# A change to a kernel

A Trainium2 kernel in Tile. Each change is traced through the code before it is run; then its result is given, and at the end why.

## The inputs

From the reference program:

~~~python
kernel_name = 'mk_flamingo_gated_d4_seqx_r4_a2a067'
~~~

The reference program's inputs, by name, type and shape:

~~~text
x: float32 [16, 128, 256]
ctx_1024: float32 [16, 128, 256]
fside_Bx1xSxS2_0: float32 [16, 1, 128, 128]
mask_BxSxS2_bk0: bool [16, 128, 128]
mask_BxS2_bk0: bool [16, 128]
g_xattn: float32 [4]
g_ffn: float32 [4]
L0_xattn_Wq: float32 [256, 256]
L0_xattn_bq: float32 [256]
L0_xattn_Wk: float32 [256, 256]
L0_xattn_bk: float32 [256]
L0_xattn_Wv: float32 [256, 256]
L0_xattn_bv: float32 [256]
L0_xattn_Wo: float32 [256, 256]
L0_xattn_bo: float32 [256]
L0_ffn_router_w: float32 [8, 256]
L0_ffn_gate_w: float32 [8, 704, 256]
L0_ffn_up_w: float32 [8, 704, 256]
L0_ffn_down_w: float32 [8, 256, 704]
L1_xattn_Wq: float32 [256, 256]
L1_xattn_bq: float32 [256]
L1_xattn_Wk: float32 [256, 256]
L1_xattn_bk: float32 [256]
L1_xattn_Wv: float32 [256, 256]
L1_xattn_bv: float32 [256]
L1_xattn_Wout: float32 [256, 256]
L1_xattn_bout: float32 [256]
L1_ffn_gate_w: float32 [8, 256]
L1_ffn_gate_bias: float32 [8]
L1_ffn_w1: float32 [8, 512, 256]
L1_ffn_w2: float32 [8, 256, 512]
L1_ffn_w3: float32 [8, 512, 256]
L1_ffn_sw1: float32 [512, 256]
L1_ffn_sw2: float32 [256, 512]
L1_ffn_sw3: float32 [512, 256]
L2_xattn_Wq: float32 [256, 256]
L2_xattn_bq: float32 [256]
L2_xattn_Wk: float32 [256, 256]
L2_xattn_bk: float32 [256]
L2_xattn_Wv: float32 [256, 256]
L2_xattn_bv: float32 [256]
L2_xattn_Wo: float32 [256, 256]
L2_xattn_bo: float32 [256]
L2_ffn_phi_w: float32 [2048, 256]
L2_ffn_phi_b: float32 [2048]
L2_ffn_expert_w: float32 [64, 256, 256]
L2_ffn_expert_b: float32 [64, 256]
L3_xattn_W_Q: float32 [256, 1024]
L3_xattn_W_K: float32 [256, 1024]
L3_xattn_W_V: float32 [256, 1024]
L3_xattn_W_O: float32 [1024, 256]
L3_ffn_Wq: float32 [256, 512]
L3_ffn_bq: float32 [512]
L3_ffn_bn_gamma: float32 [64]
L3_ffn_bn_beta: float32 [64]
L3_ffn_sub_key0: float32 [32, 32]
L3_ffn_sub_key1: float32 [32, 32]
L3_ffn_expert_down: float32 [256, 256]
L3_ffn_expert_up: float32 [256, 256]
~~~

## The kernel

This version passes the check below. Parts that the changes do not touch are left out, as marked.

~~~python
from contextlib import ExitStack
import numpy as np
import concourse.bacc as bacc
import concourse.bass as bass
import concourse.tile as tile
from concourse import mybir
from concourse._compat import with_exitstack
from concourse.bass_utils import run_bass_kernel_spmd
from concourse.masks import make_identity
F32 = mybir.dt.float32
I32 = mybir.dt.int32
BF16 = mybir.dt.bfloat16
# ... lines 13 to 15 left out
P = 128
B, S, D = 16, 128, 256
NH = 16
NG, GT = 4, 512
ENGINES = {mybir.EngineType.PE, mybir.EngineType.Activation, mybir.EngineType.DVE, mybir.EngineType.Pool}
# ... lines 21 to 23 left out
WSLOT = 4352
NBLK0 = B * S // P + 7
NBLK1 = 2 * B * S // P + 7
FEW0 = B * S // P + 4
FEW1 = 2 * B * S // P + 4
@with_exitstack
def flamingo_gated(ctx: ExitStack, tc: tile.TileContext, a, out):
    nc = tc.nc
    const = ctx.enter_context(tc.tile_pool(name="const", bufs=1))
    resid = ctx.enter_context(tc.tile_pool(name="resid", bufs=1))
    xtp = ctx.enter_context(tc.tile_pool(name="xtp", bufs=4))
    wp = ctx.enter_context(tc.tile_pool(name="wp", bufs=4))
    small = ctx.enter_context(tc.tile_pool(name="small", bufs=6))
    row = ctx.enter_context(tc.tile_pool(name="row", bufs=4))
    psum = ctx.enter_context(tc.tile_pool(name="psum", bufs=8, space=bass.MemoryType.PSUM))
    def bank(name):
        return psum.tile([P, 512], F32, tag="ps", name=name)
# ... lines 41 to 43 left out
    def load_x(b):
        nc.sync.dma_start(out=xb[b], in_=a["x"][b])
    gates = const.tile([P, 8], F32, name="gates")
    def load_gates():
        nc.sync.dma_start(out=gates[:, 0:4], in_=broadcast(a["g_xattn"], 4))
        nc.sync.dma_start(out=gates[:, 4:8], in_=broadcast(a["g_ffn"], 4))
        nc.scalar.activation(gates, gates, AF.Tanh)
    def gate_x(layer):
        return gates[:, layer : layer + 1]
    def gate_f(layer):
        return gates[:, 4 + layer : 5 + layer]
    ident = const.tile([P, P], F32, name="ident")
    make_identity(nc, ident)
    nhalf = const.tile([P, 1], F32, name="nhalf")
    nc.gpsimd.memset(nhalf, -0.5)
    ones = const.tile([P, P], F32, name="ones")
    nc.gpsimd.memset(ones, 1.0)
    before = const.tile([P, P], F32, name="before")
    nc.gpsimd.affine_select(
        out=before, in_=ones, compare_op=ALU.is_gt, fill=0.0, base=0, pattern=[[1, P]], channel_multiplier=-1
    )
    def counting(n, step, name):
        i = const.tile([P, n], I32, name=f"{name}i")
        nc.gpsimd.iota(i, pattern=[[step, n]], base=0, channel_multiplier=0)
        f = const.tile([P, n], F32, name=name)
        nc.vector.tensor_copy(f, i)
# ... lines 70 to 75 stand in the diff
    part = const.tile([P, 1], F32, name="part")
    nc.vector.tensor_copy(part, parti)
    pari = const.tile([P, 1], I32, name="pari")
# ... lines 79 to 81 left out
    nc.vector.tensor_scalar(parity[:, 0:1], parity[:, 1:2], -1.0, 1.0, ALU.mult, ALU.add)
    part1 = const.tile([P, 1], F32, name="part1")
    nc.vector.tensor_scalar(part1, part, 1.0, None, ALU.add)
# ... lines 85 to 88 left out
    normed = [tc.dram_tile([B * S, D], F32, name=f"normed{i}") for i in range(2)]
    spill = tc.dram_tile([B, P, 2048], F32, name="spill")
    results = [tc.dram_tile([(2 * B + n) * S, D], F32, name=f"results{i}") for i, n in enumerate((NBLK0, NBLK1))]
    def load_slot(src, cols, name, queue=nc.sync):
        t = wp.tile([P, WSLOT], F32, tag="w", name=name)
        queue.dma_start(out=t[:, 0:cols], in_=src)
        return t
    ctxp = ctx.enter_context(tc.tile_pool(name="ctxp", bufs=4))
    ctxT = {}
    def load_context(g):
        t = ctxp.tile([P, 2, GT], F32, tag="ctxT", name="ctxT")
        nc.sync.dma_start(out=t, in_=a["ctxT"][:, :, g * GT : (g + 1) * GT])
        ctxT[g] = t
    aw = {}
    def load_attention(layer, between=None):
# ... lines 104 to 114 stand in the diff
        for i in range(2):
# ... lines 116 to 125 stand in the diff
        nc.sync.dma_start(out=tgbo, in_=broadcast(a[f"bo{layer}"], D))
        if between is not None:
            between()
        for i, r, part in blocks:
            nc.sync.dma_start(
                out=wo[r], in_=part[:, 2560:3584].rearrange("p (c i m) -> p c i m", c=2, i=2)[:, :, i, :]
            )
        packed = {}
        for n, at in ((1, 3600), (0, 1024)):
# ... lines 135 to 141 left out
        nc.vector.tensor_scalar(bq, bqk[:, 0, :], 0.25, None, ALU.mult)
        nc.vector.tensor_scalar(tgbo, tgbo, gate_x(layer), None, ALU.mult)
        aw[layer] = dict(
            wq=packed[0], wk=packed[1], wv=t[:, 2048:2560].rearrange("p (c m) -> p c m", c=2), wo=wo,
# ... lines 146 to 156 stand in the diff
    def rsqrt(dst, src, eps):
        n = src.shape[-1]
        ve = small.tile([P, n], F32, tag=f"ve{n}", name="ve")
        nc.gpsimd.tensor_scalar(ve, src, eps, 1.0, ALU.add, ALU.mult)
        nc.gpsimd.tensor_tensor(dst, ve, nhalf.to_broadcast([P, n]), ALU.pow)
    def mean_rstd(src, eps=1e-5):
        st = small.tile([P, 6], F32, tag="st", name="st")
        nc.vector.bn_stats(out=st, in_=src)
# ... lines 165 to 169 left out
    def transposed(src, dst):
        pt = bank("pt")
        for c in range(2):
            nc.tensor.transpose(pt[:, c * P : (c + 1) * P], src[:, c * P : (c + 1) * P], ident)
        nc.scalar.copy(dst, pt[:, 0:256].rearrange("p (c t) -> p c t", c=2))
    class Norm:
        def __init__(self, into, keep=None, store=None):
            self.into, self.keep, self.store = into, keep, store
            self.known, self.rows, self.turned = {}, {}, {}
        def stats(self, b):
            self.known[b] = mean_rstd(xb[b])
        def apply(self, b):
            mv, rs = self.known.pop(b)
            xn = self.keep[b] if self.keep is not None else row.tile([P, D], F32, tag="xn", name="xn")
            nc.vector.tensor_scalar(xn, xb[b], mv[:, 0:1], rs, ALU.subtract, ALU.mult)
            if self.store is not None:
                nc.sync.dma_start(out=self.store[b * S : (b + 1) * S, :], in_=xn)
            self.rows[b] = xn
        def turn(self, b):
            transposed(self.rows.pop(b), self.into(b))
        def turn_to(self, b, ps):
            xn = self.rows.pop(b)
            for c in range(2):
                nc.tensor.transpose(ps[:, c * P : (c + 1) * P], xn[:, c * P : (c + 1) * P], ident)
            self.turned[b] = ps
        def take(self, b):
            nc.scalar.copy(self.into(b), self.turned.pop(b).rearrange("p (c t) -> p c t", c=2))
        def whole(self, b):
            self.stats(b)
            self.apply(b)
            self.turn(b)
    def in_groups(tiles, n, make):
        def into(b):
# ... lines 203 to 206 left out
    def add_gated(b, ps, gate):
        nc.vector.scalar_tensor_tensor(xb[b], ps, gate, xb[b], ALU.mult, ALU.add)
    def pipeline(n, *stages):
        for t in range(n + len(stages) - 1):
            for k, stage in enumerate(stages):
                if 0 <= t - k < n:
                    stage(t - k)
    def xattn64(layer, wqk, wvo, bias, after=()):
        G = 2
# ... lines 216 to 219 left out
        with ExitStack() as es:
            gp = es.enter_context(tc.tile_pool(name=f"qkv{layer}", bufs=2))
# ... lines 222 to 253 left out
            norm = Norm(in_groups(xnTs, G, lambda: gp.tile([P, 2, gt], F32, tag="xqT", name="xqT"))).whole
            def scores(b, half):
# ... lines 256 to 267 left out
                add, tiles = probs[b]
# ... lines 269 to 307 left out
            def output(b):
                oT = oTs.pop(b)
                po = bank("po")
                for k in range(8):
                    nc.tensor.matmul(po[:, 0:D], lhsT=oT[:, k, :], rhs=wo[:, k, :], start=(k == 0), stop=(k == 7))
                add_gated(b, po[:, 0:D], gate_x(layer))
            for t in range(B + 7 + len(after)):
                for half in range(2):
# ... lines 316 to 325 left out
                    if half == 0 and t < B:
                        norm(t)
# ... lines 328 to 330 left out
                    normalise(t - 4)
                if 0 <= t - 6 < B:
                    output(t - 6)
# ... lines 334 to 340 stand in the diff
        after, logits, take_logits, choose = after
        with ExitStack() as es:
            gp = es.enter_context(tc.tile_pool(name=f"qkv{layer}", bufs=2))
            ap = es.enter_context(tc.tile_pool(name=f"att{layer}", bufs=2))
            wq, wk, wo, bq, bk, tgbo = (w[k] for k in ("wq", "wk", "wo", "bq", "bk", "tgbo"))
            vbuf = []
            for n in range(3):
                v = gp.tile([P, 8, 48], F32, tag=f"v{n}", name="v", bufs=1)
                nc.gpsimd.memset(v[:, :, 16:32], 0.0)
                vbuf.append(v)
            kTs, qTs, xnTs, scored, probs, sums, heads, outs = {}, {}, {}, {}, {}, {}, {}, {}
            projected = {}
            raws = {}
            def keys(g):
                raws[g] = xtp.tile([P, 2, GT], F32, tag="xnT", name="kraw")
                for c in range(2):
# ... lines 357 to 361 left out
                    nc.scalar.activation(raws[g][:, c, :], pk, AF.Identity, bias=bk[:, c : c + 1])
# ... lines 363 to 407 left out
            def fetch(b):
                src, picks, _ = joining
# ... lines 410 to 415 left out
            def join(b):
# ... lines 417 to 420 left out
            norm = Norm(in_groups(xnTs, G, lambda: gp.tile([P, 2, gt], F32, tag="xqT", name="xqT")))
# ... lines 422 to 451 left out
            def exps(b, js):
                tiles, mx = scored[b]
                if js[0] == 0:
                    sums[b] = small.tile([P, NH], F32, tag="sums", name="sums", bufs=3)
# ... lines 456 to 507 left out
            def add(b):
# ... lines 509 to 511 left out
            if bias is not None:
                bias_load, mask, make = bias
# ... lines 514 to 517 left out
            def turn_norm(b):
                turning[b] = bank("pt")
                norm.turn_to(b, turning[b][:, 0:256])
            def turn_after(b):
                ps = turning.pop(b + 7, None)
                if ps is None:
                    ps = bank("pt")
                after.turn_to(b, ps[:, 256:512])
            sign = 1.0 if bias is None else -1.0
            if joining is not None:
                for b in range(3):
                    fetch(b)
            else:
                join = None
            def part(stage, *args):
                return lambda b: stage(b, *args)
            if bias is None:
                stages = (
                    (4, part(exps, (0,))),
                    (3, value_rows),
                    (1, norm.take),
# ... lines 539 to 546 stand in the diff
                    (5, turn),
                    (5, part(take_turned, nc.vector.tensor_copy, (0, 2))),
                    (0, norm.apply),
                    (7, after.apply),
                    (0, output_bias),
                    (None, mask_keys),
                    (9, choose),
                    (8, logits),
                    (6, output),
                    (8, take_logits),
                    (4, normalise),
                    (6, add),
                    (5, part(take_turned, nc.scalar.copy, (1, 3))),
                    (None, part(project, True)),
                    (3, scores),
                    (3, part(maxima, range(4))),
# ... lines 563 to 568 stand in the diff
                    (1, bias_load),
                    (2, bias_mask),
                    (3, scores),
                    (4, part(exps, (0,))),
                    (1, norm.take),
                    (8, after.take),
# ... lines 575 to 582 stand in the diff
                    (None, project),
                    (0, norm.apply),
                    (7, after.apply),
                    (0, output_bias),
                    (None, mask_keys),
                    (3, part(maxima, (0, 1, 2))),
                    (5, turn),
                    (8, logits),
                    (6, output),
                    (4, normalise),
                    (3, part(maxima, (3,))),
                    (3, take_values),
                    (6, add),
                    (5, part(take_turned, nc.scalar.copy, range(4))),
                    (None, part(project, True)),
                    (8, take_logits),
# ... lines 599 to 610 stand in the diff
        xnT = {}
        return Norm(in_groups(xnT, 4, lambda: xtp.tile([P, 2, GT], F32, tag="xnT", name="xnT")), keep), xnT
    def pick_mask(pool, vals, best, k, mask):
# ... lines 614 to 618 left out
        nc.vector.tensor_scalar(mask, rep[:, 0:8], FOUND, None, ALU.is_equal)
    class Routing:
        def __init__(self, layer, pool, npicks, nblk, wr):
            self.layer, self.pool, self.nblk, self.wr = layer, pool, nblk, wr
            self.masks = [pool.tile([P, B, 8], F32, tag=f"mask{i}", name=f"mask{i}") for i in range(npicks)]
            self.all = self.masks[0]
            if npicks > 1:
                self.all = pool.tile([P, B, 8], F32, name="maskall")
            self.cum = pool.tile([P, B + 1, 8], F32, name="cum")
            nc.gpsimd.memset(self.cum[:, 0, :], 0.0)
        def logits(self, b, xT):
# ... lines 630 to 633 left out
        def choose(self, b, vals):
            best = self.pool.tile([P, 8], F32, tag="best", name="best", bufs=2)
            nc.vector.max(out=best, in_=vals)
            pick_mask(self.pool, vals, best, 1, self.masks[0][:, b, :])
# ... lines 638 to 648 stand in the diff
            nc.tensor.matmul(
                rank[:, 0 : B * 8], lhsT=before, rhs=self.all.rearrange("p b e -> p (b e)"), start=True, stop=False
            )
            nc.tensor.matmul(
# ... lines 653 to 658 stand in the diff
                t = pool.tile([P, 16], F32, tag=f"ends{i}", name=f"ends{i}")
                nc.gpsimd.memset(t[:, 0:8], 0.0)
                ends.append(t)
            nc.vector.tensor_tensor(
                over, pn[:, 0:8].unsqueeze(2).to_broadcast([P, 8, 16]),
                steps.unsqueeze(1).to_broadcast([P, 8, 16]), ALU.is_gt,
            )
            nc.vector.tensor_reduce(ends[0][:, 8:16], over, AX.X, ALU.add)
            for i in range(3):
                nc.vector.tensor_tensor(
                    ends[i + 1][:, 8:16], ends[i][:, 8:16], ends[i][:, 8 - (1 << i) : 16 - (1 << i)], ALU.add
                )
            end = ends[3]
            place = pool.tile([P, B, 8], F32, name="place")
            nc.vector.scalar_tensor_tensor(
                place, end[:, 7:15].unsqueeze(1).to_broadcast([P, B, 8]), float(P),
                rank[:, 0 : B * 8].rearrange("p (b e) -> p b e", e=8), ALU.mult, ALU.add,
            )
            n = len(self.masks)
            at = pool.tile([P, n, B], F32, name="at")
# ... lines 679 to 692 left out
            inblk = pool.tile([P, n * B, nblk], F32, name="inblk")
            nc.vector.tensor_tensor(
                inblk, blk.unsqueeze(2).to_broadcast([P, n * B, nblk]),
                count[:, 0:nblk].unsqueeze(1).to_broadcast([P, n * B, nblk]), ALU.is_equal,
            )
            high = pool.tile([P, n * B, nblk], BF16, name="high")
            nc.vector.tensor_tensor(
                high, inblk, tiles[:, 0 : n * B].unsqueeze(2).to_broadcast([P, n * B, nblk]), ALU.mult
            )
            low = pool.tile([P, n * B, nblk], BF16, name="low")
            nc.vector.tensor_scalar(low, inblk, part1, None, ALU.mult)
            found = bank("found")
            for i in range(n * B):
                hot = pool.tile([P, P], BF16, tag="hot", name="hot", bufs=4)
                nc.vector.tensor_scalar(hot, count, row[:, i : i + 1], None, ALU.is_equal)
                for k, t in enumerate((high, low)):
                    nc.tensor.matmul(
# ... lines 710 to 715 stand in the diff
            nc.vector.tensor_scalar(self.source, tok, B * S - 1, None, ALU.bitwise_and)
            idle = pool.tile([P, nblk], F32, name="idle")
            nc.vector.scalar_tensor_tensor(idle, found[:, 0:nblk], 0.0, spare[:, 0:nblk], ALU.is_equal, ALU.mult)
            self.target = self.pool.tile([P, nblk], I32, name="target")
            nc.vector.tensor_tensor(self.target, tok, idle, ALU.add)
            past = pool.tile([P, nblk, 8], F32, name="past")
            nc.vector.tensor_tensor(
                past, end[:, 8:16].unsqueeze(1).to_broadcast([P, nblk, 8]),
                count[:, 0:nblk].unsqueeze(2).to_broadcast([P, nblk, 8]), ALU.is_le,
# ... lines 725 to 736 stand in the diff
        table = src.rearrange("e p c -> (e p) c")
        cuts = [(i0, min(256, inter - i0)) for i0 in range(0, inter, 256)]
        with ExitStack() as es:
            mp = es.enter_context(tc.tile_pool(name=f"moe{layer}", bufs=2))
            weights, again, tokens, hidden, hiddenT = {}, {}, {}, {}, {}
            def fetch(out, of, rows, j):
                nc.gpsimd.indirect_dma_start(
                    out=out, out_offset=None, in_=of,
                    in_offset=bass.IndirectOffsetOnAxis(ap=rows[:, j : j + 1], axis=0),
                )
            def load(j):
                load_weights(j)
                load_tokens(j)
            def load_weights(j):
                w = again.get(j)
                if w is None:
                    w = wp.tile([P, WSLOT], F32, tag="w", name=f"we{layer}")
# ... lines 754 to 760 stand in the diff
                xT = mp.tile([P, 2, P], F32, tag="xT", name="xT")
                transposed(tokens[j], xT)
                tokens[j] = xT
            def gate_up(j, cut):
                i0, m = cut
                wgu = weights[j][:, 0 : 4 * inter].rearrange("p (g c i) -> p c g i", g=2, c=2)
                if i0 == 0:
                    hidden[j] = mp.tile([P, inter], F32, tag="h", name="h")
                pg = bank("pg")
                for k in range(2):
                    nc.tensor.matmul(
                        pg[:, 0 : 2 * m].rearrange("p (g i) -> p g i", g=2), lhsT=tokens[j][:, k, :],
                        rhs=wgu[:, k, :, i0 : i0 + m], start=(k == 0), stop=(k == 1),
                    )
                sg = mp.tile([P, 256], F32, tag="sg", name="sg", bufs=3)
                nc.scalar.activation(sg[:, 0:m], pg[:, 0:m], AF.Silu)
                nc.vector.tensor_tensor(hidden[j][:, i0 : i0 + m], sg[:, 0:m], pg[:, m : 2 * m], ALU.mult)
            def turn_hidden(j):
                h = hidden.pop(j)
                hT = mp.tile([P, nic, P], F32, tag="hT", name="hT")
                for c0 in range(0, nic, 4):
# ... lines 782 to 788 left out
                    full = min(n, inter // P - c0)
                    nc.scalar.copy(hT[:, c0 : c0 + full, :], pt[:, 0 : full * P].rearrange("p (c t) -> p c t", c=full))
                    if full < n:
                        nc.vector.tensor_copy(hT[0:m, c0 + full, :], pt[0:m, full * P : n * P])
                hiddenT[j] = hT
            def down(j):
                wd = weights.pop(j)[:, 4 * inter : width].rearrange("p (c d) -> p c d", c=nic)
                hT = hiddenT.pop(j)
                pd = bank("pd")
                for ic in range(nic):
                    m = min(P, inter - ic * P)
                    nc.tensor.matmul(
                        pd[:, 0:D], lhsT=hT[0:m, ic, :], rhs=wd[0:m, ic, :], start=(ic == 0), stop=(ic == nic - 1)
                    )
                y = mp.tile([P, D], F32, tag="y", name="y", bufs=3)
                nc.vector.tensor_copy(y, pd[:, 0:D])
                i = nc.gpsimd.indirect_dma_start(
                    out=results[layer], in_=y, in_offset=None,
                    out_offset=bass.IndirectOffsetOnAxis(ap=routing.target[:, j : j + 1], axis=0),
# ... lines 808 to 816 stand in the diff
                    if first <= t - 1 < last:
# ... lines 818 to 878 stand in the diff
            nc.sync.dma_start(out=wr, in_=a["rw0"])
            routing = Routing(0, rp, 1, NBLK0, wr)
            vals = [rp.tile([P, 16], F32, tag=f"lg{i}", name=f"lg{i}") for i in range(2)]
# ... lines 882 to 884 left out
            def into(b):
                turned[b] = rp.tile([P, 2, P], F32, tag="rT", name="rT", bufs=2)
                return turned[b]
            products = {}
            def logits(b):
# ... lines 890 to 900 stand in the diff
            wr = rp.tile([P, 2, 8], F32, name="wr1")
            nc.sync.dma_start(out=wr, in_=a["rw1"])
            gb = rp.tile([P, 8], F32, name="gb1")
            nc.sync.dma_start(out=gb, in_=broadcast(a["gb1"], 8))
            routing = Routing(1, rp, 2, NBLK1, wr)
            weights = [const.tile([P, B], F32, tag=f"wt{i}", name=f"wt{i}") for i in range(2)]
            xnT = {}
            into = in_groups(xnT, 4, lambda: xtp.tile([P, 2, GT], F32, tag="xnT", name="xnT"))
# ... lines 909 to 911 left out
            for i in range(2):
                t = rp.tile([P, 4, 8], F32, tag=f"top{i}", name=f"top{i}")
                nc.gpsimd.memset(t, SENT)
                tops.append(t)
# ... lines 916 to 918 left out
            def logits(b):
                products[b] = routing.logits(b, xnT[b // 4][:, :, b % 4 * S : (b % 4 + 1) * S])
            def take_logits(b):
                pr = products.pop(b)
                red = small.tile([P, 1], F32, tag="red1", name="red")
                nc.vector.tensor_reduce(red, pr, AX.X, ALU.max, negate=True)
# ... lines 925 to 932 stand in the diff
                    nc.vector.tensor_tensor(vals[:, :, 0:8], lg[:, g, :], gb.unsqueeze(1).to_broadcast([P, 4, 8]), ALU.add)
                    best = rp.tile([P, 4, 8], F32, tag="best4", name="best4")
                    for i in range(4):
                        nc.vector.max(out=best[:, i, :], in_=vals[:, i, :])
                    for k, t in enumerate(tops):
                        nc.vector.tensor_copy(t[:, :, 0 : k + 1], best[:, :, 0 : k + 1])
                elif b >= 4 and part == 1:
                    g = slice(g.start - 4, g.start)
                    for t, mask in zip(tops, (routing.masks[0], routing.all)):
                        rep = rp.tile([P, 4, 16], F32, tag="rep4", name="rep4", bufs=2)
                        for i in range(4):
                            nc.vector.match_replace(
                                out=rep[:, i, :], in_to_replace=t[:, i, :], in_values=vals[:, i, :], imm_value=FOUND
                            )
                        nc.vector.tensor_scalar(mask[:, g, :], rep[:, :, 0:8], FOUND, None, ALU.is_equal)
                elif b >= 4 and part == 2:
                    g = slice(g.start - 4, g.start)
                    first, both = routing.masks[0][:, g, :], routing.all[:, g, :]
                    nc.vector.tensor_tensor(routing.masks[1][:, g, :], both, first, ALU.subtract)
                    for i in range(g.start, g.stop):
                        routing.count(i)
                    for t, m in zip(weights, routing.masks):
                        own = rp.tile([P, 4, 8], F32, tag="own4", name="own4")
                        nc.vector.tensor_tensor(own, lg[:, g, :], m[:, g, :], ALU.mult)
                        nc.vector.tensor_reduce(t[:, g], own, AX.X, ALU.add)
# ... lines 958 to 969 stand in the diff
            kept = es.enter_context(ExitStack())
            kp = kept.enter_context(tc.tile_pool(name="keep", bufs=1))
            keep = [kp.tile([P, D], F32, tag=f"k{b}", name=f"k{b}") for b in range(B)]
            norm, xnT = norm_stage(keep)
            attention2((norm, None, None, None), joining)
            yp = es.enter_context(tc.tile_pool(name="soft", bufs=1))
            pb = yp.tile([P, 2048], F32, name="phib")
            nc.sync.dma_start(out=pb, in_=broadcast(a["phib"], 2048))
            phi = load_slot(a["phi"], 4096, "phi")[:, 0:4096].rearrange("p (c n) -> p c n", c=2)
            yt = [yp.tile([P, 2, D], F32, tag=f"yt{c}", name=f"yt{c}") for c in range(8)]
            for c in range(8):
                for i in range(2):
                    e0 = 8 * c + 4 * i
                    nc.sync.dma_start(
                        out=yt[c][:, i, :], in_=a["eb2"][e0 : e0 + 4].unsqueeze(1).to_broadcast([4, 32, D])
# ... lines 985 to 987 left out
            def load_experts(n):
                ews[n] = load_slot(a["ew2"][n], 4096, f"ew{n}")[:, 0:4096].rearrange("p (e c d) -> p e c d", e=8, c=2)
# ... lines 990 to 1046 left out
                    t = xtp.tile([P, 2, GT], F32, tag="xnT", name="cwe").rearrange("p c t -> p (c t)")
# ... lines 1048 to 1065 left out
            def combine_exp(b, q):
                part = logits_of(b, q * 512, 512)
# ... lines 1068 to 1168 left out
            with tc.tile_pool(name="comb", bufs=3) as cp:
# ... lines 1170 to 1210 left out
    def attention_ffn3():
        norm, xnT = norm_stage()
        attention3(after=[norm.whole])
        with ExitStack() as es:
            kp = es.enter_context(tc.tile_pool(name="pk", bufs=1))
            pp = es.enter_context(tc.tile_pool(name="pw", bufs=2))
            wt = load_slot(a["w3"], 2048, "w3", nc.gpsimd)
            wq = wt[:, 0:1024].rearrange("p (c m) -> p c m", c=2)
            wd = wt[:, 1024:1536].rearrange("p (c m) -> p c m", c=2)
# ... lines 1220 to 1255 left out
            stats = kp.tile([P, 4, NG, 6], F32, name="stats")
# ... lines 1257 to 1328 left out
            def products(b):
                qn = squares.pop(b)[:, 1]
                ps = bank("ps")
# ... lines 1332 to 1355 left out
            def weigh(b):
# ... lines 1357 to 1368 left out
                rest = pp.tile([P, 1], F32, tag="rest", name="rest", bufs=3)
# ... lines 1370 to 1378 left out
            def mix(b):
                pr, rest = picked.pop(b)
                we = bank("we")
# ... lines 1382 to 1388 left out
            def weight(b):
                ew = pp.tile([P, D], F32, tag="ew", name="ew")
                nc.vector.tensor_tensor(ew, eh[b], summed.pop(b)[:, 0:D], ALU.mult)
                mixed[b] = ew
            def turn(b):
                turned[b] = pp.tile([P, 2, P], F32, tag="eT", name="eT")
                transposed(mixed.pop(b), turned[b])
            def project(b):
                eT = turned.pop(b)
                outs[b] = bank("po")
                for k in range(2):
                    nc.tensor.matmul(outs[b][:, 0:D], lhsT=eT[:, k, :], rhs=wu[:, k, :], start=(k == 0), stop=(k == 1))
            def leave(b):
                add_gated(b, outs.pop(b)[:, 0:D], gate_f(3))
# ... lines 1403 to 1407 left out
            with tc.manual_schedule(engines=ENGINES):
                for t in range(B + 7):
# ... lines 1410 to 1416 stand in the diff
            def load(b):
                m = rp.tile([P, S], a["mask"].dtype, tag="m", name="m")
                nc.sync.dma_start(out=m, in_=a["mask"][b])
                r = rp.tile([P, S], F32, tag="r", name="r")
                nc.sync.dma_start(out=r, in_=a["rel"][b])
                loaded[b] = m, r
            def mask(b):
                mf = rp.tile([P, S], F32, tag="mf", name="mf")
                nc.gpsimd.tensor_scalar(mf, loaded[b][0], -1.0, HUGE, ALU.add, ALU.mult)
                return mf
            def make(b, mf):
                r = loaded.pop(b)[1]
                f = rp.tile([P, 1], F32, tag="f", name="f")
                nc.vector.tensor_reduce(f, mf, AX.X, ALU.max)
# ... lines 1431 to 1437 stand in the diff
        with tc.tile_pool(name="kpm", bufs=1) as rp:
            m = rp.tile([P, B, S], a["mask_k"].dtype, name="mk")
            nc.sync.dma_start(out=m, in_=a["mask_k"].unsqueeze(0).to_broadcast([P, B, S]))
            def bias(b):
                mf = rp.tile([P, S], F32, tag="mf", name="mf", bufs=2)
                nc.vector.tensor_scalar(mf, m[:, b, :], -HUGE, None, ALU.mult)
                return mf
            xattn64(3, wa, wb, bias, after)
    def attention0(after):
        xattn16(0, after=after)
    def attention2(after, joining):
        load_attention(2)
        xattn16(2, after=after, joining=joining)
    attention_ffn2(attention_ffn1(attention_ffn0()))
    attention_ffn3()
def _rows(w, c):
    n = w.shape[-1]
    return w.reshape(*w.shape[:-2], c, P, n).swapaxes(-3, -2).reshape(*w.shape[:-2], P, c * n)
def _head_slots(w):
    o = np.zeros((*w.shape[:-1], NH, 32), w.dtype)
    o[..., 0:16] = w.reshape(*w.shape[:-1], NH, 16)
# ... lines 1459 to 1467 left out
def _experts(gate, up, down):
    inter = gate.shape[1]
    nic = -(-inter // P)
# ... lines 1471 to 1473 left out
def layout(i):
# ... lines 1475 to 1477 left out
    shared = [np.concatenate([i[f"L1_ffn_{w}"], i[f"L1_ffn_s{w}"][None]]) for w in ("w1", "w3", "w2")]
    arrays = dict(
# ... lines 1480 to 1484 left out
        mask=i["mask_BxSxS2_bk0"],
# ... lines 1486 to 1490 left out
        we0=_experts(i["L0_ffn_gate_w"], i["L0_ffn_up_w"], i["L0_ffn_down_w"]),
# ... lines 1492 to 1496 left out
        we1=_experts(*shared),
# ... lines 1498 to 1531 left out
~~~

## The check

Each version is built for the chip and then run in the instruction-level simulator with its race detector on. The run must end, and the outputs must be finite and agree with the reference within bounds. A version can fail by a data race, a semaphore race, a deadlock, NaN or inf, wrong values, a read of memory that it has not written, or a refusal by the build. The simulator fills memory that was never written with NaN and refuses most reads of bytes that still belong to an earlier tile. Tile gives a tile its slot at its first write; tiles of one tag take their slots in the order in which the code first writes them, while other ready work may be reordered; a deadlock over slots is found when the kernel is built. The race detector takes semaphore waits and drains, with what follows from them, as order. Queue order serves between TensorE's matmuls and transposes, except in the row-tile case below; on another engine it does not order a compute instruction's write after an earlier compute instruction's read, whatever the distance. It also counts as data races, when nothing orders them, two engines on one PSUM bank and 32-partition quadrant, reads included; two matmuls from different row tiles of one tiling mode into one bank and quadrant; and two Pool instructions in which different Q7 cores both read or both write the same 16 partitions, the cores being counted from each operand's start partition. A wait on an engine's compute instruction covers its earlier compute instructions. Most reads of SBUF or PSUM bytes last written under another tensor's name are refused, padding included.

## Change 1, to the kernel above

~~~diff
--- before.py
+++ after.py
@@ -70,6 +70,7 @@
         return f
     count = counting(P, 1, "count")
     steps = counting(16, P, "steps")
+    nc.vector.memset(steps[:, 0:1], -1.0)
     tiles = counting(2 * B, P, "tiles")
     parti = const.tile([P, 1], I32, name="parti")
     nc.gpsimd.iota(parti, pattern=[[0, 1]], base=0, channel_multiplier=1)
@@ -104,11 +105,6 @@
         t = wp.tile([P, WSLOT], F32, tag="w", name=f"aw{layer}")
         src = a[f"aw{layer}"]
         nc.sync.dma_start(out=t[:, 1024:2048], in_=src[:, 1024:2048])
-        if between is not None:
-            load_context(0)
-            for b in range(2):
-                load_x(b)
-            load_gates()
         bqk = t[:, 3328:3332].rearrange("p (n c) -> p n c", n=2)
         wo = t[:, 2560:3072].rearrange("p (c m) -> p c m", c=2)
         blocks = []
@@ -116,10 +112,20 @@
             for j in range(4):
                 blocks.append((i, slice(64 * i + 16 * j, 64 * i + 16 * (j + 1)), src[32 * j : 32 * j + 16, :]))
         for i, r, part in blocks:
-            nc.sync.dma_start(
+            (nc.sync if between is None else nc.scalar).dma_start(
                 out=bqk[r], in_=part[:, 3584:3592].rearrange("p (n c i) -> p n c i", n=2, c=2)[:, :, :, i]
             )
+        if between is not None:
+            load_context(0)
+            for b in range(2):
+                load_x(b)
+            load_context(1)
+            load_gates()
         nc.sync.dma_start(out=t[:, 0:1024], in_=src[:, 0:1024])
+        if between is not None:
+            for b in range(2, 4):
+                load_x(b)
+            load_context(2)
         nc.sync.dma_start(out=t[:, 2048:2560], in_=src[:, 2048:2560])
         nc.sync.dma_start(out=t[:, 3340:3596], in_=broadcast(a[f"bv{layer}"], D))
         tgbo = t[:, 3072:3328]
@@ -146,11 +152,10 @@
             bq=bq, bk=bqk[:, 1, :], bv=t[:, 3340:3596], tgbo=tgbo,
         )
     def load_others():
-        for b in range(2, 10):
+        for b in range(4, 10):
             load_x(b)
-            if b % 2:
-                if b // 2 < NG:
-                    load_context(b // 2)
+            if b == 5:
+                load_context(3)
     load_attention(0, load_others)
     for b in range(10, B):
         load_x(b)
@@ -334,7 +339,7 @@
                 for k, stage in enumerate(after):
                     if 0 <= t - 7 - k < B:
                         stage(t - 7 - k)
-    def xattn16(layer, bias=None, after=None, joining=None):
+    def xattn16(layer, bias=None, after=None, joining=None, draining=None):
         w = aw[layer]
         G = 2
         gt = G * S
@@ -539,8 +544,8 @@
                     (8, after.take),
                     (6, take_heads),
                     (4, part(exps, (1, 2, 3))),
-                    (0, join),
-                    (0, norm.stats),
+                    (-1, join),
+                    (-1, norm.stats),
                     (7, after.stats),
                     (None, project),
                     (3, take_values),
@@ -563,6 +568,7 @@
                     (0, turn_norm),
                     (7, turn_after),
                     (5, values),
+                    (None, draining),
                 )
             else:
                 stages = (
@@ -575,8 +581,8 @@
                     (6, take_heads),
                     (4, part(exps, (1, 2, 3))),
                     (7, after.stats),
-                    (0, join),
-                    (0, norm.stats),
+                    (-1, join),
+                    (-1, norm.stats),
                     (9, choose),
                     (2, bias_make),
                     (3, value_rows),
@@ -599,12 +605,14 @@
                     (0, turn_norm),
                     (7, turn_after),
                     (5, values),
+                    (None, draining),
                 )
             with tc.manual_schedule(engines=ENGINES):
                 for t in range(-1, B + 11):
                     for lag, stage in stages:
                         if lag is None:
-                            stage(t)
+                            if stage is not None:
+                                stage(t)
                         elif stage is not None and 0 <= t - lag < B + (2 if stage == choose and layer == 1 else 0):
                             stage(t - lag)
     def norm_stage(keep=None):
@@ -638,11 +646,14 @@
             self.count(b)
         def count(self, b):
             nc.vector.tensor_tensor(self.cum[:, b + 1, :], self.cum[:, b, :], self.all[:, b, :], ALU.add)
-        def solve(self):
+        def solve(self, fillers=None):
             nblk, cum = self.nblk, self.cum
             with tc.tile_pool(name=f"solve{self.layer}", bufs=1) as pool:
-                self.fill(pool, nblk, cum)
-        def fill(self, pool, nblk, cum):
+                with tc.manual_schedule(engines=ENGINES):
+                    nc.scalar.activation(pool.tile([P, 1], F32, name="warm"), nhalf, AF.Silu)
+                    self.fill(pool, nblk, cum, fillers or [lambda: None] * 4)
+        def fill(self, pool, nblk, cum, fillers):
+            fillers[0]()
             pn = bank("pn")
             nc.tensor.matmul(pn[:, 0:8], lhsT=ones, rhs=cum[:, B, :], start=True, stop=True)
             rank = bank("rank")
@@ -653,6 +664,7 @@
                 rank[:, 0 : B * 8], lhsT=ones, rhs=cum[:, 0:B, :].rearrange("p b e -> p (b e)"),
                 start=False, stop=True,
             )
+            fillers[1]()
             over = pool.tile([P, 8, 16], F32, name="over")
             ends = []
             for i in range(4):
@@ -710,6 +722,7 @@
                         found[:, 0:nblk], lhsT=hot, rhs=t[:, i, :],
                         start=(i == 0 and k == 0), stop=(i == n * B - 1 and k == 1),
                     )
+            fillers[2]()
             tok = pool.tile([P, nblk], I32, name="tok")
             nc.vector.tensor_scalar(tok, found[:, 0:nblk], -1.0, None, ALU.add)
             self.source = self.pool.tile([P, nblk], I32, name="source")
@@ -725,12 +738,13 @@
             )
             expert = pool.tile([P, nblk], F32, name="expert")
             nc.vector.tensor_reduce(expert, past, AX.X, ALU.add)
-            nc.vector.tensor_scalar(expert, expert, 7.0, float(P), ALU.min, ALU.mult)
+            nc.gpsimd.tensor_scalar(expert, expert, 7.0, float(P), ALU.min, ALU.mult)
             self.rows = self.pool.tile([P, nblk], I32, name="rows")
-            nc.vector.tensor_scalar(self.rows, expert, part, None, ALU.add)
+            nc.gpsimd.tensor_scalar(self.rows, expert, part, 1.0, ALU.add, ALU.mult)
             self.used = self.pool.tile([P, 1], I32, name="used")
-            nc.vector.tensor_copy(self.used, end[:, 15:16])
-    def sorted_experts(routing, src, inter, few, lead=None):
+            nc.gpsimd.tensor_copy(self.used, end[:, 15:16])
+            fillers[3]()
+    def sorted_experts(routing, src, inter, few, first, lead=None, last=None):
         layer, nblk = routing.layer, routing.nblk
         nic = (inter + P - 1) // P
         width = 4 * inter + nic * D
@@ -754,7 +768,7 @@
                 fetch(w[:, 0:width], table, routing.rows, j)
                 weights[j] = w
             def load_tokens(j):
-                xr = mp.tile([P, D], F32, tag="xr", name="xr", bufs=5)
+                xr = routing.pool.tile([P, D], F32, tag="xr", name="xr", bufs=6)
                 fetch(xr, normed[layer], routing.source, j)
                 tokens[j] = xr
             def turn_tokens(j):
@@ -808,9 +822,9 @@
                 )
                 tc.declare_no_dep(i.ins, group=f"results{layer}", reason="each row of results is written once")
                 tc.add_to_no_dep_group(f"results{layer}", i.ins)
-            def blocks(first, last, ahead):
+            def blocks(first, last):
                 for t in range(first - 1, last + 1):
-                    if ahead == 3 and first + 3 <= t + 3 < last:
+                    if first + 3 <= t + 3 < last:
                         load(t + 3)
                     if first <= t < last:
                         gate_up(t, cuts[0])
@@ -818,61 +832,81 @@
                         turn_hidden(t - 1)
                     if first <= t + 1 < last:
                         turn_tokens(t + 1)
+                    if t < first and behind is not None:
+                        behind()
+                        load(2)
                     if first <= t < last:
                         for cut in cuts[1:]:
                             gate_up(t, cut)
                     if first <= t - 1 < last:
                         down(t - 1)
-                    if ahead < 3 and first + 2 <= t + 1 < last:
-                        load_weights(t + 1)
-            for j in range(2):
-                load(j)
+            weights[0] = first
+            with tc.manual_schedule(engines=ENGINES):
+                load_tokens(0)
+                load_weights(1)
+                load_tokens(1)
+                one = wp.tile([P, WSLOT], F32, tag="w", name=f"we{layer}")
+                for j in range(few, nblk):
+                    again[j] = one
+                if last is None:
+                    load(2)
             if lead is not None:
                 lead()
             used = nc.values_load(
                 routing.used[0:1, 0:1], min_val=1, max_val=nblk,
                 skip_runtime_bounds_check_because="it only steers the branch",
             )
+            behind = None
             with tc.If(used > few):
                 for j in range(few, nblk):
-                    load_tokens(j)
-                for j in range(few, few + 2):
-                    load_weights(j)
-                for j in range(few, nblk - 2):
-                    again[j + 2] = weights[few + (j - few) % 2]
-                blocks(few, nblk, 2)
-            load(2)
-            blocks(0, few, 3)
-    def shared_expert(t, inter, xnT, gate):
-        nic = inter // P
-        wgu = t[:, 0 : 4 * inter].rearrange("p (g c i) -> p g c i", g=2, c=2)
-        wd = t[:, 4 * inter : 4 * inter + nic * D].rearrange("p (c d) -> p c d", c=nic)
-        with tc.tile_pool(name="shared", bufs=2) as mp:
-            hTs = {}
-            def gate_up(g):
-                hTs[g] = mp.tile([P, nic, GT], F32, tag="hT", name="hT")
-                for ic in range(nic):
-                    ps = [bank("pg"), bank("pu")]
-                    for i in range(2):
-                        for k in range(2):
-                            nc.tensor.matmul(
-                                ps[i], lhsT=wgu[:, i, k, ic * P : (ic + 1) * P], rhs=xnT[g][:, k, :],
-                                start=(k == 0), stop=(k == 1),
-                            )
-                    sg = mp.tile([P, GT], F32, tag="sg", name="sg", bufs=3)
-                    nc.scalar.activation(sg, ps[0], AF.Silu)
-                    nc.vector.tensor_tensor(hTs[g][:, ic, :], sg, ps[1], ALU.mult)
-            def down(g):
-                hT = hTs.pop(g)
-                for i in range(4):
-                    pd = bank("pd")
-                    for ic in range(nic):
-                        nc.tensor.matmul(
-                            pd[:, 0:D], lhsT=hT[:, ic, i * S : (i + 1) * S], rhs=wd[:, ic, :],
-                            start=(ic == 0), stop=(ic == nic - 1),
-                        )
-                    add_gated(4 * g + i, pd[:, 0:D], gate)
-            pipeline(NG, gate_up, down)
+                    load(j)
+                    blocks(j, j + 1)
+            behind = last
+            blocks(0, few)
+    class Shared:
+        def __init__(self, t, inter, xnT, gate):
+            self.pool, self.xnT, self.gate = None, xnT, gate
+            self.nic = inter // P
+            self.wgu = t[:, 0 : 4 * inter].rearrange("p (g c i) -> p g c i", g=2, c=2)
+            self.wd = t[:, 4 * inter : 4 * inter + self.nic * D].rearrange("p (c d) -> p c d", c=self.nic)
+            self.hTs, self.sums, self.gated = {}, {}, {}
+        def product(self, g, ic, i):
+            ps = self.sums[g, ic, i] = bank("pgu")
+            for k in range(2):
+                nc.tensor.matmul(
+                    ps, lhsT=self.wgu[:, i, k, ic * P : (ic + 1) * P], rhs=self.xnT[g][:, k, :],
+                    start=(k == 0), stop=(k == 1),
+                )
+        def bend(self, g, ic):
+            sg = self.gated[g, ic] = self.pool.tile([P, GT], F32, tag="sg", name="sg", bufs=3)
+            nc.scalar.activation(sg, self.sums.pop((g, ic, 0)), AF.Silu)
+        def hide(self, g, ic):
+            if ic == 0:
+                self.hTs[g] = self.pool.tile([P, self.nic, GT], F32, tag="hT", name="hT")
+            nc.vector.tensor_tensor(
+                self.hTs[g][:, ic, :], self.gated.pop((g, ic)), self.sums.pop((g, ic, 1)), ALU.mult
+            )
+        def gate_up(self, g, first=0):
+            for ic in range(first, self.nic):
+                for i in range(2):
+                    self.product(g, ic, i)
+                self.bend(g, ic)
+                self.hide(g, ic)
+        def down(self, g):
+            hT = self.hTs.pop(g)
+            for i in range(4):
+                pd = bank("pd")
+                for ic in range(self.nic):
+                    nc.tensor.matmul(
+                        pd[:, 0:D], lhsT=hT[:, ic, i * S : (i + 1) * S], rhs=self.wd[:, ic, :],
+                        start=(ic == 0), stop=(ic == self.nic - 1),
+                    )
+                add_gated(4 * g + i, pd[:, 0:D], self.gate)
+        def rest(self, done):
+            self.gate_up(0, done)
+            for g in range(1, NG):
+                self.gate_up(g)
+                self.down(g - 1)
     def attention_ffn0():
         with tc.tile_pool(name="r0", bufs=1) as rp:
             wr = rp.tile([P, 2, 8], F32, name="wr0")
@@ -890,11 +924,14 @@
                 products[b] = routing.logits(b, turned.pop(b))
             def take_logits(b):
                 nc.vector.tensor_copy(vals[b % 2][:, 0:8], products.pop(b))
+            first = []
             def choose(b):
+                if b == 4:
+                    first.append(load_slot(a["we0"][0], a["we0"].shape[2], "we0"))
                 routing.choose(b, vals[b % 2])
             attention0((Norm(into, store=normed[0]), logits, take_logits, choose))
             routing.solve()
-            sorted_experts(routing, a["we0"], 704, FEW0)
+            sorted_experts(routing, a["we0"], 704, FEW0, first[0])
         return results[0], 1, lambda i, b: gate_f(0)
     def attention_ffn1(joining):
         with tc.tile_pool(name="r1", bufs=1) as rp:
@@ -925,8 +962,11 @@
                 nc.scalar.activation(lg[:, b, :], pr, AF.Exp, bias=red, accum_out=tot[:, b : b + 1])
             def wide(t):
                 return t.unsqueeze(2).to_broadcast([P, 4, 8])
+            ready = []
             def choose(b):
                 part, g = (b + 1) % 4, slice(b // 4 * 4, b // 4 * 4 + 4)
+                if b in (4, 6):
+                    ready.append(load_slot(a["we1"][8 if b == 4 else 0], 3072, "ws"))
                 if part == 0:
                     nc.vector.reciprocal(tot[:, g], tot[:, g])
                     nc.vector.tensor_tensor(lg[:, g, :], lg[:, g, :], wide(tot[:, g]), ALU.mult)
@@ -958,12 +998,35 @@
                     if g.stop == B:
                         for t in weights:
                             nc.vector.tensor_scalar(t, t, gate_f(1), None, ALU.mult)
-            attention1((Norm(into, store=normed[1]), logits, take_logits, choose), joining)
-            ws = load_slot(a["we1"][8], 3072, "ws")
-            routing.solve()
-            def shared():
-                shared_expert(ws, 512, xnT, gate_f(1))
-            sorted_experts(routing, a["we1"][0:8], 512, FEW1, shared)
+            with ExitStack() as es:
+                shared = []
+                def draining(t):
+                    if B + 5 <= t < B + 7:
+                        shared[0].product(0, 0, t - B - 5)
+                def open_shared(b):
+                    if b == 8:
+                        shared.append(Shared(ready[0], 512, xnT, gate_f(1)))
+                    choose(b)
+                attention1((Norm(into, store=normed[1]), logits, take_logits, open_shared), joining, draining)
+                sh = shared[0]
+                sh.pool = es.enter_context(tc.tile_pool(name="shared", bufs=2))
+                def gap0():
+                    for i in range(2):
+                        sh.product(0, 1, i)
+                    for ic in range(2):
+                        sh.bend(0, ic)
+                def gap1():
+                    sh.hide(0, 0)
+                    for i in range(2):
+                        sh.product(0, 2, i)
+                    sh.bend(0, 2)
+                def gap3():
+                    for ic in (1, 2):
+                        sh.hide(0, ic)
+                routing.solve((gap0, gap1, lambda: None, gap3))
+                sorted_experts(
+                    routing, a["we1"][0:8], 512, FEW1, ready[1], lambda: sh.rest(3), lambda: sh.down(NG - 1)
+                )
         return results[1], 2, lambda i, b: weights[i][:, b : b + 1]
     def attention_ffn2(joining):
         with ExitStack() as es:
@@ -1410,7 +1473,7 @@
                     for lag, stage in stages:
                         if 0 <= t - lag < B:
                             stage(t - lag)
-    def attention1(after, joining):
+    def attention1(after, joining, draining):
         load_attention(1)
         with tc.tile_pool(name="rel", bufs=3) as rp:
             loaded = {}
@@ -1431,7 +1494,7 @@
                 nc.vector.tensor_scalar(f, f, -1.0, None, ALU.is_ge)
                 nc.vector.scalar_tensor_tensor(r, r, 0.25, mf, ALU.mult, ALU.add)
                 return r, f
-            xattn16(1, (load, mask, make), after, joining)
+            xattn16(1, (load, mask, make), after, joining, draining)
     def attention3(after):
         wa = load_slot(a["wqk3"], 4096, "wqk3", nc.gpsimd)
         wb = load_slot(a["wvo3"], 4096, "wvo3", nc.gpsimd)
~~~

### Trace

1. Hunks in order.
- H1: `memset(steps[:, 0:1], -1.0)` on const tile `steps`.
- H2, H3, H4: layer-0 loads reordered; `bqk` DMAs go to the scalar queue when `between` is set; `load_others` covers x 4..9 and context 3.
- H5 to H9: `xattn16` gains `draining`; `join` and `norm.stats` move from lag 0 to -1; a None stage is skipped.
- H10 to H12: `solve` runs under `manual_schedule`, with a `warm` Silu and four fillers.
- H13: `expert`, `rows`, `used` move to GpSimd.
- H14: tag `xr` moves to `routing.pool`, bufs 6.
- H15, H16: block 0 uses preloaded `first`; new tile `one` of tag `w` serves blocks `few..nblk-1` in the `If`; class `Shared` (banks `pgu`, `pd`; tags `sg`, `hT`).
- H17 to H19: `choose` preloads `w` tiles; two `pgu` banks are opened in attention 1; gaps fill `solve`.
- H20, H21: `draining` passed through.

2. H1. `steps` was 0,128,...,1920 and is now -1,128,... `over` is `pn > steps`, so an expert with 0 tokens now counts 1 block; counts from 1 up are unchanged. Block total: sum of ceil(n/128) over 8 experts. Layer 0 has 2048 tokens: with k empty experts the total is at most 16+(8-k-1)+k = 23 = `NBLK0`. Layer 1 gives 32+7 = 39 = `NBLK1`. Expert 0 always owns block 0, so `weights[0] = first` with `a["we0"][0]` and `a["we1"][0]` is the right table row. An all-idle block writes through `spare` targets, whose definition is left out.

3. H2 to H4. x 0,1 then 2,3 then 4..9 then 10..15; contexts 0,1,2,3: every index is loaded once. `tgbo` is scaled by `gate_x` after `load_gates` in code order. Tile tracks DMA completion on the scalar queue as on sync.

4. Lag -1. The loop starts at t=-1, so `t - lag` = 0 at the first trip; b=15 runs at t=14. `norm.stats(b)` at t=b-1 precedes `norm.apply(b)` at t=b. `join` stands before `stats` in both lists. `fetch(0..2)` is issued before the loop, so `join(0)` has its source. The `small` tags `mv` and `rs` have 6 slots; their tiles now live one trip longer, beside `after.stats` at lag 7: about three live tiles. The body of `join` is left out.

5. H13. `expert`, `part`, `end = ends[3]`, `rows`, `used` are all SBUF tiles, so GpSimd touches no PSUM. The values are integers up to 7·128+127 = 1023, exact in fp32. Consecutive Pool instructions on `expert` use all 128 partitions from partition 0, so each Q7 core reads its own 16.

6. Tag `w`, 4 slots, layer 0. `first` is written at `choose(4)`, t=13; live then: `aw0` and `first`. After attention `aw0` is released. In code order the writes are: weights 1, weights 2 (`last is None: load(2)`), then `one`, first written inside the `If` by `load(20)`. That makes first, w1, w2, `one`: 4 of 4. After the `If`, `load(3)` at t=0 takes the slot `one` leaves. `load(4)` at t=1 needs `first` released by `down(0)`, written later in trip t=1. It is a GpSimd DMA outside `manual_schedule`; `down(0)` matmuls do not depend on it, and the earlier version ran `ahead == 3` on the same 4 slots. The y scatter of `down(0)` does not read `first`, so no cycle forms.

7. Tag `w`, layer 1. `ready[0]` at t=13, `ready[1]` at t=15, beside `aw1`: 3. After attention: `ready[0]`, `ready[1]`, w1, and `one` in the `If`: 4 of 4. `ready[0]` is released by `behind()` = `sh.down(3)` at t=-1, then `load(2)` follows. This is why `load(2)` is deferred: with it ahead of the `If`, five tiles would be live.

8. Inside the `If`, `blocks(j, j+1)`: t=j-1 `turn_tokens(j)`, with `behind` None; t=j `gate_up`; t=j+1 `turn_hidden`, `down(j)`. `first+3 <= t+3 < last` is never true. Each `load(j)` rewrites `one` after `down(j-1)` has read it, ordered by Tile on one tile. Tag `xr`: 3 tiles from outside (2 in layer 1) plus one at a time inside, within 6. `one` is created by `tile()` outside the `If` and written only inside; it is never read outside. How the builder places its release is not printed.

9. Closure `behind`. It is assigned in `sorted_experts` before any `blocks` call, None first, then `last`. For layer 0 `last` is None and `load(2)` ran earlier; for layer 1 it runs at t=-1, before `turn_tokens(2)` at t=1.

10. Shared data. `draining` at t=21,22 reads `xnT[0]`, complete after `after.take(3)` at t=11. `shared[0]` exists from b=8, t=17. Chunks: ic=0 products in draining, ic=1 in `gap0`, ic=2 in `gap1`, ic=3 in `gate_up(0, 3)`. `hide(0,0)` in `gap1` allocates `hT`; `hide` 1,2 in `gap3`. `rest` runs `down(0..2)`, `last` runs `down(3)`; all 16 `xb` get the add once, before `join` of layer 2. `xnT` holds 4 of 4 `xtp` slots until `gate_up(0, 3)`, `xnT[3]` its slot until `gate_up(3)`, and `kraw` tiles of layer 1 precede them as before. `hT` bufs 2: g3 is written before `down(2)` frees g2, with g1 freed: 2 live. `sg` bufs 3: (0,0),(0,1), then (0,0) freed, (0,2): at most 2 to 3.

11. PSUM, 8 banks, under `manual_schedule`. In `gap0`: four `pgu`; two gate banks freed by `bend`. Then `pn`, `rank`: 4 live. `gap1` frees (0,0,1), adds two, frees one: (0,1,1), (0,2,1), `pn`, `rank`, later `found`: 5. `hide` runs on DVE in `gap3`, and no DVE instruction ahead of it needs a bank that only `hide` frees. In attention at t=21,22 only lags 6 to 9 remain (b ≤ 15 needs lag ≥ 6), so two extra held banks meet a draining pipeline. Each `pgu` bank is read by one engine only.

12. Pool order and space. `shared` opens after `rel`, `qkv`, `att` close, then `solve1`, then `moe1`, nested. `shared`: hT 2×8 KiB + sg 3×2 KiB = 22 KiB, now beside `solve1` (`inblk` 32·39·4 = 4992 B, `high`, `low` 2496 B each); it already coexisted with `moe1` in the lead. `xr` adds 6 KiB to `r0`/`r1`, which are open during attention. The attention total cannot be formed, since the tile lines are left out.

13. `warm` reads `nhalf`, written by memset; Silu(-0.5) is finite and unused.

14. Weighing. No printed line gives a certain fault. Open risks, ranked: 6 KiB more during attention (refusal), then the tag `w` at exactly 4 of 4 across the `If` (deadlock at build). The riskiest new access is `gate_up(0)` reading `first` as block 0's weights, closed by `memset(steps[:, 0:1], -1.0)`; the slot count closes on `behind(); load(2)`. The forecast is a pass.

Verdict before the run: it passes the check (chance of passing: 62 in 100).

### Result

The version passed the check. It also gave the right result on a Trainium2 chip.

## Why change 1 passed

A near version deadlocked:

~~~text
DeadlockException: Deadlock detected!
Tile xr_2791 (needed by I-2787, BassTileConditionalBlock from kernel.py::860) is waiting for a slot of tag 'xr' (without tag= or offset=, a tile's tag is its name) of pool 'r0' (bufs=5); only 3 of that tag's slots are held (by xr_2758, xr_2766, xr_2775), but this control-flow block can't start until as many are free as its body uses.
If the tiles on a line above must be live at the same time, raise bufs= for their tag or give some of them another tag.
  line 1591, in kernel: with tile.TileContext(nc) as tc:
~~~

From that version to this one:

~~~diff
--- before.py
+++ after.py
@@ -769,5 +769,5 @@
                 weights[j] = w
             def load_tokens(j):
-                xr = routing.pool.tile([P, D], F32, tag="xr", name="xr", bufs=5)
+                xr = routing.pool.tile([P, D], F32, tag="xr", name="xr", bufs=6)
                 fetch(xr, normed[layer], routing.source, j)
                 tokens[j] = xr
~~~

The deciding place is tag `xr` at `tc.If(used > few)`. The rule comes from the message: a control-flow block cannot start until as many slots are free as its body uses.

In layer 0 `last is None`, so `load_tokens(0)`, `load_tokens(1)` and `load(2)` write three `xr` tiles ahead of the `If`. They are freed only by `turn_tokens` in `blocks(0, few)`, after it. No other `xr` tile of that pool is written ahead of the block, so these are the held `xr_2758`, `xr_2766` and `xr_2775` of pool `r0`.

The body runs `load(j)` for j = 20, 21, 22 (`FEW0` = 20, `NBLK0` = 23), which makes three more tiles. The message prints no count for the body, but two free slots were too few, which fits all three being counted, although in code order each is turned before the next is loaded.

With `bufs=5` two slots are free, and the holders cannot be released until the block has run, so the build deadlocks. With `bufs=6` the count is 3 + 3 = 6, with no slot to spare. Layer 1 defers `load(2)` until after the `If` and needs 2 + 3 = 5.

The kernel before the change passed with `bufs=5` because `load(2)` stood after the `If`: 2 + 3 = 5.

The trace in hindsight. Step 8 reached the deciding tag but closed it with the wrong count: "plus one at a time inside, within 6". The block needs three free slots at entry, so layer 0 stands at 6 of 6 and layer 1 at 5 of 6. Step 14 therefore left the slots of `xr` out of its risks. Steps 2, 6 and 7 recount correctly: 23 and 39 blocks, tag `w` at 4 of 4. The pass settles the doubts over attention space and the release of `one`. Steps 2 (`spare`), 4 (`join`, `mv`, `rs`) and 12 rested on left-out lines.

To carry over. When a change moves a load ahead of a `tc.If`, add the tiles of that tag that are held at entry and freed only after the block to the slots that the body uses, which can be more than its code order keeps live at once, and compare the sum with `bufs`. The number of tiles that the body uses, `one` included although it is created outside, is only a safe upper bound for those slots: the same body creates three `xT` tiles on `bufs=2`, with none held at entry, and the build accepts it.
